# A change to a kernel

A Trainium2 kernel in raw Bass. Each change is traced through the code before it is run; then its result is given, and at the end why.

## The inputs

From the reference program:

~~~python
kernel_name = 'mk_gnn_ffn_d2_gnn_r8_2bf898'
~~~

The reference program's inputs, by name, type and shape:

~~~text
x: float32 [6250, 256]
src: int32 [106250]
dst: int32 [106250]
edge_attr_3: float32 [106250, 3]
L0_gnn_W: float32 [256, 256]
L0_gnn_a_src: float32 [8, 32]
L0_gnn_a_dst: float32 [8, 32]
L0_gnn_edge_W: float32 [256, 3]
L0_gnn_edge_b: float32 [256]
L0_gnn_bias: float32 [256]
L0_ffn_W_fx: float32 [256, 512]
L0_ffn_b_fx: float32 [512]
L0_ffn_W_x: float32 [256, 512]
L0_ffn_b_x: float32 [512]
L0_ffn_W_slice: float32 [64, 64]
L0_ffn_b_slice: float32 [64]
L0_ffn_W_q: float32 [64, 64]
L0_ffn_W_k: float32 [64, 64]
L0_ffn_W_v: float32 [64, 64]
L0_ffn_W_out: float32 [512, 256]
L0_ffn_b_out: float32 [256]
L0_ffn_temperature: float32 [1, 8, 1, 1]
L1_gnn_W_u: float32 [8, 256]
L1_gnn_b_u: float32 [8]
L1_gnn_W_v: float32 [8, 256]
L1_ffn_Wr: float32 [256, 8]
L1_ffn_br: float32 [8]
L1_ffn_ln_g: float32 [8, 256]
L1_ffn_ln_b: float32 [8, 256]
L1_ffn_W1: float32 [8, 256, 1024]
L1_ffn_b1: float32 [8, 1024]
L1_ffn_W2: float32 [8, 1024, 256]
L1_ffn_b2: float32 [8, 256]
~~~

## The kernel

This version passes the check below. Parts that the changes do not touch are left out, as marked.

~~~python
import numpy as np
import concourse.bass as bass
from concourse import mybir
from contextlib import ExitStack
F32 = mybir.dt.float32
BF16 = mybir.dt.bfloat16
I32 = mybir.dt.int32
ALU = mybir.AluOpType
ACT = mybir.ActivationFunctionType
AX = mybir.AxisListType.X
N = 6250
E = 106250
# ... lines 13 to 16 left out
NT = N // P
EP = E // P
Q = 128
QT = -(-N // Q)
NPAD = QT * Q
QL = N - (QT - 1) * Q
# ... lines 23 to 34 left out
X = 8
HID = 1024
MT = 106
# ... lines 38 to 43 left out
    def link(self, ins, wait=True):
# ... lines 45 to 48 left out
    def wait(self, n=None):
# ... lines 50 to 56 left out
def over(ap, axis, n):
    a = ap.unsqueeze(axis)
    shape = list(a.shape)
    shape[axis] = n
    return a.broadcast_to(shape)
def peeled(eng, n, body):
    body(0, True)
    with eng.Fori(1, n) as u:
        body(u, False)
class Mem:
    def __init__(self, nc, stack):
        self.nc, self.stack, self.sems = nc, stack, []
        stack.callback(self.clear)
    def clear(self):
        if self.sems:
            self.nc.clear_and_free_semaphores(self.sems)
            self.nc.all_engine_barrier()
    def sb(self, name, shape, dt=F32):
        return self.stack.enter_context(self.nc.sbuf_tensor(name, shape, dt))
    def ps(self, name, shape, dt=F32):
        return self.stack.enter_context(self.nc.psum_tensor(name, shape, dt))
    def sem(self, name):
        self.sems.append(self.nc.alloc_semaphore(name))
        return self.sems[-1]
class Norm:
# ... lines 82 to 87 left out
    def statistics(self, eng, v, x):
        n = self.unroll
        with eng.Fori(0, self.nt // n) as u:
# ... lines 91 to 111 left out
def sort_nodes(nc, K, ins, dr):
    with ExitStack() as stack:
        m = Mem(nc, stack)
# ... lines 115 to 117 left out
def prepare(nc, K, ins, dr, kept):
    with ExitStack() as stack:
        m = Mem(nc, stack)
# ... lines 121 to 133 left out
        R = 5
# ... lines 135 to 146 left out
        x_in = m.sem("p_x_in"); e_in = m.sem("p_e_in"); w_in = m.sem("p_w_in"); d_in = m.sem("p_d_in")
# ... lines 148 to 150 left out
        idx_ok = m.sem("p_idx_ok"); landed = [m.sem(f"p_landed{r}") for r in range(R)]
# ... lines 152 to 154 left out
        with nc.Block() as block:
            @block.sync
            def _(sp):
                sp.dma_start(dst0[:], ins["dst"].rearrange("(p e) -> p e", p=P)[:, 0:1], allow_slow_non_contiguous=True).then_inc(d_in, 16)
                sp.dma_start(x[:], ins["x"].rearrange("(p t) c -> p t c", t=NT)).then_inc(x_in, 16)
# ... lines 160 to 165 left out
                sp.dma_start(dr["rows0"][N:NPAD, :], zrow[:]).then_inc(misc_out, 16)
# ... lines 167 to 174 left out
            def _(pool):
# ... lines 176 to 207 left out
                def gather(u, r):
                    pool.wait_ge(idx_ok, u * R + (r + 1))
                    pool.sem_inc(pace, 1)
                    pool.indirect_dma_start(out=drow[:, r, :], out_offset=None, in_=dview,
                                            in_offset=bass.IndirectOffsetOnAxis(ap=idx[r][:, 0:1], axis=0)
                                            ).then_inc(landed[r], 16)
                with pool.Fori(0, NT // R) as u:
# ... lines 215 to 217 left out
            def _(dve):
# ... lines 219 to 221 left out
                dve.wait_ge(d_in, 16)
# ... lines 223 to 234 left out
                dve.wait_ge(x_in, 16)
# ... lines 236 to 243 left out
                for r in range(R):
                    v.tensor_copy(idx[r][:], blk_i[:, r:r + 1]).then_inc(idx_ok, 1)
                def count(u, r, more):
# ... lines 247 to 251 left out
                    if more:
                        v.tensor_copy(idx[r][:], blk_i[:, bass.ds(t + R, 1)]).then_inc(idx_ok, 1)
                    return last
                with dve.Fori(0, NT // R - 1) as u:
# ... lines 256 to 287 left out
def order(nc, K, dr, kept):
    with ExitStack() as stack:
        m = Mem(nc, stack)
        x, row, wx, RB = kept.x, kept.row, kept.wx, kept.RB
        rstd, nbias = kept.norm.rstd, kept.norm.nbias
        W = 2 * RB
# ... lines 294 to 308 left out
        R = 5
# ... lines 310 to 329 left out
        rows0 = dr["rows0"][0:N, :].rearrange("(p t) c -> p t c", t=NT)
        cols = [(a, min(a + 8, NT)) for a in range(0, NT, 8)]
        with nc.Block() as block:
            @block.sync
            def _(sp):
# ... lines 335 to 337 left out
                with sp.Fori(0, NT // W) as u:
                    for r in range(W):
                        sp.wait_ge(row_ok, W * u + (r + 1))
                        sp.dma_start(rows0[:, bass.ds(W * u + r, 1), :].rearrange("p a c -> p (a c)"), row[:, r % RB, :]).then_inc(row_out[r % RB], 16)
# ... lines 342 to 346 left out
                sp.dma_start(K["pt"][:], dr["noderec"].rearrange("(t q) c -> q t c", q=Q)).then_inc(pt_in, 16)
# ... lines 348 to 375 left out
            def _(pool):
                pool.iota(rec[:, :, 0], pattern=[[1, NT]], base=0, channel_multiplier=NT).then_inc(iota_ok, 1)
                def scatter(u, r):
                    pool.wait_ge(ready, u * R + (r + 1))
                    pool.sem_inc(pace, 1)
                    pool.indirect_dma_start(out=dr["noderec"], out_offset=bass.IndirectOffsetOnAxis(ap=idx[r][:, 0:1], axis=0),
                                            in_=srow[r][:], in_offset=None).then_inc(sent[r], 16)
                with pool.Fori(0, NT // R) as u:
# ... lines 384 to 386 left out
            def _(dve):
# ... lines 388 to 409 left out
                ch.link(v.reduce_sum(posf[:], rank[:], axis=AX))
# ... lines 411 to 421 left out
                v.tensor_copy(K["rp"][:], K["pt"][:, :, 1])
                v.tensor_copy(K["deg"][:], K["pt"][:, :, 2]).then_inc(deg_ok, 1)
                dve.wait_ge(dT_ok, 1)
                ch.link(v.reduce_max(dmax[:], pD[:], axis=AX))
# ... lines 426 to 434 left out
                v.tensor_copy(K["wt"][:, 0:QT], pC[:, 1, 0:QT])
                v.tensor_scalar(tail[:, 0:1], pC[:, 0, QT:QT + 1], 3.0, None, ALU.add)
                ch.link(v.tensor_scalar(tail[:, 2:3], pC[:, 1, QT:QT + 1], 4.0, None, ALU.add))
                v.tensor_scalar(tail[:, 1:2], tail[:, 0:1], 2, None, ALU.arith_shift_right)
                ch.link(v.tensor_scalar(K["wt"][:, QT + 1:QT + 2], tail[:, 2:3], 2, None, ALU.arith_shift_right))
                v.tensor_scalar(K["ct"][:, QT + 1:QT + 2], tail[:, 1:2], -2.0, None, ALU.add)
                v.tensor_scalar(K["wt"][:, QT:QT + 1], K["wt"][:, QT + 1:QT + 2], 4.0, None, ALU.mult)
                ch.link(v.tensor_scalar(K["ct"][:, QT:QT + 1], tail[:, 1:2], 4.0, None, ALU.mult))
                v.tensor_scalar(K["lt"][:], K["ct"][:, 1:QT + 1], -1.0, None, ALU.add)
            @block.tensor
            def _(pe):
                t_ = nc.tensor
                pe.wait_ge(hot_ok, 1)
                for j, (a, b) in enumerate(cols):
                    w = (b - a) * NB
                    h = hot[:, a:b, :].rearrange("p t b -> p (t b)")
                    if j:
                        pe.wait_ge(taken, j)
                    t_.matmul(pR[:, 0:w], K["tri"][0:P, 0:P], h, start=True, stop=True)
                    t_.matmul(pTt[:, 0:w], K["ones"][0:P, 0:P], h, start=True, stop=True).then_inc(mm_ok, 1)
                def turn(t, b):
                    pe.wait_ge(xn_ok, t + 1)
                    for k in range(2):
                        last = t_.transpose(pT[b][:, k, 0:P], xn[:, b, k * 128:(k + 1) * 128], K["ident"][0:P, 0:P])
                    last.then_inc(t_ok, 1)
                def product(t, b, early):
                    pe.wait_ge(xnT_ok, t + 1)
                    if not early:
                        pe.sem_inc(pace, 1)
                        pe.wait_ge(row_ok, t - 1)
                    for k in range(2):
                        last = t_.matmul(pH[b][:, 0:D + 2 * H], xnT[:, b, k, :], wx[:, k, :], start=(k == 0), stop=(k == 1))
                    last.then_inc(h_ok, 1)
                def group(u, first, last_group):
                    for r in range(W):
                        if r < W - 1 or not last_group:
                            turn(W * u + (r + 1), (r + 1) % 2)
                        product(W * u + r, r % 2, first and r < 2)
                turn(0, 0)
                paired(pe, NT // W, group)
                pe.wait_ge(deg_ok, 1)
                t_.transpose(pD[:], K["deg"][:], K["ident"][:]).then_inc(dT_ok, 1)
                pe.wait_ge(cnt_ok, 1)
                t_.matmul(pC[0:1, 0, 0:QT + 1], cf[:], K["tri"][0:QT, 0:QT + 1], start=True, stop=True)
# ... lines 479 to 485 stand in the diff
    widx = m.sb("x_widx", [Q, B], I32)
    y = m.sb("x_y", [Q, 1])
    last_e = m.sb("x_last_e", [Q, 1])
    back = m.sb("x_back", [Q, 1])
    left = m.sb("x_left", [Q, 1])
# ... lines 491 to 497 stand in the diff
    def of_tile(eng, t):
        return (eng.value_load(K["wt"][0:1, bass.ds(t, 1)], min_val=0, max_val=WMAX - 1),
                eng.value_load(K["wt"][0:1, bass.ds(t + 1, 1)], min_val=1, max_val=WMAX))
    with nc.Block() as block:
        @block.gpsimd
        def _(pool):
# ... lines 504 to 512 stand in the diff
                if not (isinstance(f, int) and f < B):
                    pool.wait_ge(put, 16 * (f - B + 1))
# ... lines 515 to 529 stand in the diff
            act.wait_ge(const_ok, 2)
            with act.Fori(0, QT) as t:
                lo, hi = of_tile(act, t)
                act.wait_ge(ych, lo + t + 1)
                act.sem_inc(pace, 1)
                s.activation(y[:], K["y0"][:, bass.ds(t, 1)], ACT.Relu).then_inc(ych, 1)
                with act.Fori(lo, hi) as f:
                    act.wait_ge(masked, f + 1)
                    act.sem_inc(pace, 1)
                    act.wait_ge(ych, f + t + 2)
                    act.sem_inc(pace, 1)
                    s.activation(widx[:, bass.ds(f % B, 1)], y[:], ACT.Identity, bias=last_e[:], scale=-1.0).then_inc(idx_ok, 1)
                    s.activation(y[:], y[:], ACT.Relu, bias=back[:]).then_inc(ych, 1)
        @block.vector
        def _(dve):
            v = nc.vector
            v.memset(left[:], 0.0).then_inc(och, 1)
            v.memset(mk[:], 0.0).then_inc(masked, B)
            with dve.Fori(0, QT) as t:
                lo, hi = of_tile(dve, t)
                dve.wait_ge(och, lo + t + 1)
                dve.sem_inc(pace, 1)
                v.tensor_copy(left[:], K["deg"][:, bass.ds(t, 1)])
                v.tensor_copy(dcur[:], K["ct"][0:1, bass.ds(t, 1)]).then_inc(och, 1)
                with dve.Fori(lo, hi) as f:
                    dve.wait_ge(och, t + f + 2)
                    dve.sem_inc(pace, 1)
                    dve.wait_ge(win_ok, f + 1)
                    dve.sem_inc(pace, 1)
                    v.tensor_copy(dest[:, bass.ds(f % B, 1)], dcur[:])
                    v.tensor_scalar(mk[:], K["iota64"][:, 0:WIN * C], left[:], float(N), ALU.is_ge, ALU.mult).then_inc(mch, 1)
                    v.tensor_scalar(dcur[:], dcur[:], float(WIN), None, ALU.add)
                    v.tensor_scalar(left[:], left[:], -float(WIN * C), None, ALU.add).then_inc(och, 1)
                    dve.wait_ge(mch, f + 1)
                    dve.sem_inc(pace, 1)
                    src = win[:, bass.ds(f % B, 1), :, 0].rearrange("p a e -> p (a e)")
                    v.tensor_tensor(src, src, mk[:], ALU.max).then_inc(masked, 1)
        @block.sync
        def _(sp):
            n = fourth(sp)
            def store(u, first):
                for b in range(B):
                    f = B * u + b
                    sp.wait_ge(win_in[b], 16 * u + 16)
                    sp.sem_inc(win_ok, 1)
                    sp.wait_ge(masked, f + B + 1)
                    sp.sem_inc(pace, 1)
                    to = sp.value_load(dest[0:1, b:b + 1], min_val=0, max_val=CMAX - WIN)
                    if not (first and b == 0):
                        sp.wait_ge(put, 16 * f)
                    sp.dma_start(dr["slots"][bass.ds(to, WIN), :, :].rearrange("a q c -> q a c"),
                                 win[:, b, :, :].rearrange("p (a e) c -> p a (e c)", a=WIN)).then_inc(put, 16)
            peeled(sp, n, store)
            sp.wait_ge(put, 16 * B * n)
            sp.sem_inc(pace, 1)
def graph(nc, K, ins, dr, layer):
    first_layer = layer == 0
    rows_d, xk = dr[f"rows{layer}"], K["x"]
    L = f"g{layer}_"
    MW = D + H
    with ExitStack() as stack:
        m = Mem(nc, stack)
# ... lines 592 to 598 stand in the diff
        msg = m.sb(L + "msg", [Q, 2, C, MW])
        al = m.sb(L + "al", [Q, 2, (C + 1) * H])
        dd = m.sb(L + "dd", [Q, 2, (C + 1) * H])
        cs = m.sb(L + "cs", [Q, 2, H])
        accs = m.sb(L + "accs", [Q, 2, MW])
        den = m.sb(L + "den", [Q, H])
        accf = m.sb(L + "accf", [Q, MW])
        pA = m.ps(L + "pA", [Q, 2, 512])
        pp = m.ps(L + "pp", [Q, 512])
        if first_layer:
            LW = HD + 2
            ew = m.sb(L + "ew", [128, C, D])
            prod = m.sb(L + "prod", [Q, 2, C * H, LW])
            recT = m.sb(L + "recT", [128, 2, Q])
            pE = m.ps(L + "pE", [Q, 2, C * D])
            pRT = m.ps(L + "pRT", [REC, 512])
        else:
            sdst = K["sdst"]
            fin = m.sb(L + "fin", [Q, D])
        S = lambda n: m.sem(L + n)
# ... lines 619 to 625 stand in the diff
        def bounds(eng, t):
            return (eng.value_load(K["ct"][0:1, bass.ds(t, 1)], min_val=0, max_val=CMAX - 2 * WIN),
                    eng.value_load(K["lt"][0:1, bass.ds(t, 1)], min_val=2, max_val=CMAX - WIN))
        def by_tile(eng, body, end):
            def tile(t, lo, last):
                body(t, lo, True, False, False)
                with eng.Fori(lo + 1, last) as i:
                    body(t, i, False, False, False)
                body(t, last, False, True, isinstance(t, int) and t == QT - 1)
                return last
            tile(0, 0, bounds(eng, 0)[1])
            with eng.Fori(1, QT - 1) as t:
                tile(t, *bounds(eng, t))
            end(tile(QT - 1, *bounds(eng, QT - 1)))
        with nc.Block() as block:
            @block.sync
            def _(sp):
                n2 = groups(sp, K)
                if first_layer:
                    sp.wait_ge(w_zero, 2)
                    for j in range(C):
                        sp.dma_start(ew[4 * j + 1:4 * j + 4, j, :], ins["L0_gnn_edge_WT"]).then_inc(w_in, 16)
                        sp.dma_start(ew[REC:REC + 1, j, :], ins["L0_gnn_edge_b"].unsqueeze(0)).then_inc(w_in, 16)
# ... lines 649 to 665 stand in the diff
                        sp.sem_inc(pace, 1)
                else:
                    for r in range(R):
                        relay(n2 + 1, r)
# ... lines 670 to 687 stand in the diff
                                                    ).then_inc(rows_in[r], 16)
# ... lines 689 to 695 stand in the diff
                    gather(u, False)
            @block.tensor
            def _(pe):
                t_ = nc.tensor
                n2 = groups(pe, K)
                def transpose(u, r):
                    first = isinstance(u, int) and u == 0 and r == 0
                    u, r = u + r // R, r % R
                    pe.wait_ge(rec_in[r], 16 * u + 16)
                    if not first:
                        pe.sem_inc(pace, 1)
                        pe.wait_ge(recT_ok, 4 * u + r)
                    t_.transpose(pRT[:, 0:Q], recs[:, r, :], K["ident"][:]).then_inc(recT_ps, 1)
                def encode(i, b, early):
                    pe.wait_ge(recT_ok, i + 1)
                    if not early:
                        pe.sem_inc(pace, 1)
                        pe.wait_ge(enc_free, i - 1)
                    for c in range(0, C * D, 512):
                        last = t_.matmul(pE[:, b, c:c + 512], recT[:, b, :], ew[:].rearrange("p c d -> p (c d)")[:, c:c + 512], start=True, stop=True)
                    last.then_inc(enc_ok, 1)
                def aggregate(i, b, first):
                    pe.wait_ge(msg_ok, i + 1)
                    pe.sem_inc(pace, 1)
                    if not first:
                        pe.wait_ge(acc_ok, i)
                        pe.sem_inc(pace, 1)
                    for j in range(C):
                        t_.matmul(pA[:, b, 0:MW], K["ident"][:], msg[:, b, j, :], start=(j == 0), stop=False)
                    pe.wait_ge(acc_ok, i + 1)
                    t_.matmul(pA[:, b, 0:MW], K["ident"][:], accs[:, b, :], start=False, stop=True).then_inc(agg_ok, 1)
                def group(u, first):
                    for r in range(R):
                        i = 4 * u + r
                        if first_layer:
                            encode(i + 2, r % 2, False)
                            transpose(u, r + 3)
                        if not (first and r == 0):
                            aggregate(i - 1, (r - 1) % 2, first and r == 1)
                pe.wait_ge(w_zero, 3)
                t_.matmul(pA[:, 1, 0:MW], K["ident"][:], accs[:, 0, :], start=True, stop=True).then_inc(agg_ok, 1)
                if first_layer:
                    pe.wait_ge(w_in, 32 * C)
                    transpose(0, 0)
                    transpose(0, 1)
                    encode(0, 0, True)
                    transpose(0, 2)
                    encode(1, 1, True)
                peeled(pe, n2 + 2, group)
                aggregate(4 * n2 + 7, 1, False)
            @block.scalar
            def _(act):
                s = nc.scalar
                def record(i, b, early):
                    act.wait_ge(recT_ps, i + 1)
                    act.sem_inc(pace, 1)
                    if not early:
                        act.wait_ge(enc_ok, i - 1)
# ... lines 754 to 759 stand in the diff
                        act.wait_ge(dd_ok, i - 1)
                        act.sem_inc(pace, 1)
                    to = prod[:, bass.ds(i % 2, 1), :, :].rearrange("p a (c h) w -> p (a c) h w", h=H)
                    s.activation(to[:, :, :, HD], rows[:, bass.ds(i % R, 1), :, D:D + H].rearrange("p a c w -> p (a c) w"), ACT.Copy)
                    s.activation(to[:, :, :, HD + 1], over(row_of(dall[:, bass.ds(t, 1), D + H:RW]), 1, C), ACT.Copy).then_inc(lane_ok, 1)
                def body(t, i, opens, closes, ends):
                    start = isinstance(i, int) and i == 0
                    b2 = bass.ds(i % 2, 1)
                    act.wait_ge(dd_ok, i + 1)
                    act.sem_inc(pace, 1)
                    if not start:
                        act.wait_ge(agg_ok, i)
                        act.sem_inc(pace, 1)
                    d_ = row_of(dd[:, b2, :])
                    s.activation(by_chunk_head(msg[:, b2, :, :])[:, :, :, HD], d_[:, 0:C * H].rearrange("p (c h) -> p c h", h=H), ACT.Exp)
                    s.activation(pp[:, 0:C * H], d_[:, 0:C * H], ACT.Exp).then_inc(pp_ok, 1)
                    if not opens:
                        s.activation(row_of(cs[:, b2, :]), d_[:, C * H:], ACT.Exp).then_inc(cs_ok, 1)
                    if first_layer and not ends:
                        lanes(t + 1 if closes else t, i + 1, start)
                    if first_layer:
                        record(i + 3, bass.ds((i + 1) % 2, 1), False)
                    act.wait_ge(agg_ok, i + 1)
                    act.sem_inc(pace, 1)
                    of, to = row_of(pA[:, bass.ds((i + 1) % 2, 1), 0:MW]), row_of(accs[:, b2, :])
                    if opens:
                        s.activation(accf[:], of, ACT.Copy).then_inc(cs_ok, 1)
                        s.activation(to, of, ACT.Copy, scale=0.0).then_inc(acc_ok, 1)
                    else:
                        act.wait_ge(cs_ok, i + 1)
                        act.sem_inc(pace, 1)
                        of, to = by_head(of), by_head(to)
                        for h in range(H):
                            last = s.activation(to[:, h, :], of[:, h, :], ACT.Copy, scale=row_of(cs[:, b2, h:h + 1]))
                        last.then_inc(acc_ok, 1)
                if first_layer:
                    act.wait_ge(w_zero, 3)
                    record(0, 0, True)
                    record(1, 1, True)
                    record(2, 0, False)
                    lanes(0, 0, True)
                by_tile(act, body, lambda n: None)
            @block.vector
            def _(dve):
                v = nc.vector
                NL = 3
                v.memset(al[:], 0.0).then_inc(w_zero, 1)
                if first_layer:
                    v.memset(recT[:], 1.0)
                    v.memset(ew[:], 0.0).then_inc(w_zero, 1)
                v.memset(accs[:], 0.0).then_inc(w_zero, 1 if first_layer else 2)
# ... lines 811 to 816 stand in the diff
                    to = prod[:, b2, :, 0:HD].rearrange("p a (c h) w -> p (a c) h w", h=H)
                    v.scalar_tensor_tensor(to, row_of(pE[:, b2, :]).rearrange("p (c h w) -> p c h w", c=C, h=H), 0.0,
                                           over(by_head(row_of(dall[:, bass.ds(t, 1), 0:D])), 1, C), ALU.max, ALU.mult).then_inc(enc_free, 1)
                def messages(i):
                    b2, b4 = bass.ds(i % 2, 1), bass.ds(i % R, 1)
                    dve.wait_ge(pp_ok, i + 1)
                    dve.sem_inc(pace, 1)
                    if first_layer:
                        to, of, by = by_chunk_head(msg[:, b2, :, :])[:, :, :, 0:HD], by_chunk_head(rows[:, b4, :, 0:D]), over(heads(pp[:, 0:C * H]), 3, HD)
                    else:
                        chans = lambda ap: ap.rearrange("p a c (w h) -> p (a c) w h", h=H)
                        to, of, by = chans(msg[:, b2, :, 0:D]), chans(rows[:, b4, :, 0:D]), over(heads(pp[:, 0:C * H]), 2, HD)
                    v.tensor_tensor(to, of, by, ALU.mult).then_inc(msg_ok, 1)
                def finish(t, got):
                    fc = Chain(dve, fch, (2 if first_layer else 3) * t)
                    fc.link(v.tensor_scalar(den[:], by_head(got)[:, :, HD], 1e-10, None, ALU.max))
                    fc.link(v.reciprocal(den[:], den[:]))
                    if first_layer:
                        to = row_of(dall[:, bass.ds(t, 1), 0:D])
                        v.tensor_tensor(by_head(to), by_head(got)[:, :, 0:HD], over(den[:], 2, HD), ALU.mult)
                    else:
                        fc.link(v.tensor_tensor(heads(fin[:]), heads(got[:, 0:D]), over(den[:], 1, HD), ALU.mult))
                        to = row_of(xk[:, bass.ds(t, 1), :])
                        v.tensor_tensor(to, to, fin[:], ALU.add).then_inc(x_ok, 1)
                def body(t, i, opens, closes, ends):
                    start = isinstance(i, int) and i == 0
                    b2, o2 = bass.ds(i % 2, 1), bass.ds((i + 1) % 2, 1)
                    ch = Chain(dve, cch, i * NL)
                    alb = row_of(al[:, b2, :])
                    mnb = row_of(al[:, o2, C * H:])
                    sc = alb[:, 0:C * H]
                    if first_layer:
                        dve.wait_ge(enc_free, i + 1)
                        dve.sem_inc(pace, 1)
                        dve.wait_ge(lane_ok, i + 1)
                        dve.sem_inc(pace, 1)
                        ch.link(v.reduce_sum(sc, prod[:, b2, :, :].rearrange("p a g w -> p (a g) w"), axis=AX), wait=False)
                    else:
                        dve.wait_ge(rows_ok, i + 1)
                        dve.sem_inc(pace, 1)
                        ch.link(v.tensor_tensor(heads(sc), rows[:, bass.ds(i % R, 1), :, D:D + H].rearrange("p a c w -> p (a c) w"),
                                                over(row_of(sdst[:, bass.ds(t, 1), :]), 1, C), ALU.add), wait=False)
                    if not start:
                        messages(i - 1)
# ... lines 861 to 863 left out
                    ch.link(v.reduce_max(mnb, alb[:, 0:n * H].rearrange("p (c h) -> p h c", h=H), axis=AX))
                    v.tensor_tensor(heads(row_of(dd[:, b2, :])[:, 0:n * H]), heads(alb[:, 0:n * H]), over(mnb, 1, n), ALU.subtract).then_inc(dd_ok, 1)
                    assert ch.n == NL, ch.n
                    if first_layer and not ends:
                        products(t + 1 if closes else t, i + 1)
                    if closes and not (isinstance(t, int) and t == 0):
                        dve.wait_ge(cs_ok, i)
                        dve.sem_inc(pace, 1)
                        finish(t - 1, accf[:])
                def end(i):
                    messages(i)
                    dve.wait_ge(agg_ok, i + 2)
                    dve.sem_inc(pace, 1)
                    finish(QT - 1, row_of(pA[:, bass.ds(i % 2, 1), 0:MW]))
                if first_layer:
                    products(0, 0)
                by_tile(dve, body, end)
        if first_layer:
            with nc.Block() as block:
                @block.vector
                def _(dve):
                    dve.wait_ge(x_in, 16 * QT)
                    nc.vector.tensor_tensor(xk[:], xk[:], dall[:, :, 0:D], ALU.add).then_inc(x_ok, 1)
                    dve.wait_ge(x_ok, 1)
def paired(eng, n, body):
    body(0, True, False)
    with eng.Fori(1, n - 1) as u:
        body(u, False, False)
    body(n - 1, False, True)
def slice_ffn(nc, K, ins, dr):
    with ExitStack() as stack:
        m = Mem(nc, stack)
# ... lines 896 to 909 left out
        with ExitStack() as s2:
            m2 = Mem(nc, s2)
            T = lambda n: m2.sem("f0_" + n)
# ... lines 913 to 920 left out
            x_in = T("x_in"); w_in = T("w_in")
            bxb_ok = T("bxb_ok"); w_ok = T("w_ok"); vch = T("vch"); stats = T("stats"); sq = T("sq"); done = T("done")
            with nc.Block() as block:
                @block.sync
                def _(sp):
                    sp.dma_start(bias[:], ins["L0_gnn_bias"].unsqueeze(0).broadcast_to([Q, D])).then_inc(x_in, 16)
# ... lines 927 to 952 left out
                def _(dve):
                    v = nc.vector
                    ch = Chain(dve, vch)
                    dve.wait_ge(x_in, 16)
# ... lines 957 to 973 left out
        with ExitStack() as s2:
            m2 = Mem(nc, s2)
            T = lambda n: m2.sem("f1_" + n)
            XB, W = 6, 6
# ... lines 978 to 988 left out
            zeroed = T("zeroed"); z_out = T("z_out")
            one = T("one"); xn_ok = T("xn_ok"); t_ok = T("t_ok"); xnT_ok = T("xnT_ok"); lg_ok = T("lg_ok"); sub_ok = T("sub_ok")
            exp_ok = T("exp_ok"); sw_ok = T("sw_ok"); s_ok = T("s_ok"); swT_ok = T("swT_ok"); fch = T("fch"); bch = T("bch"); pace = T("pace"); tok = T("tok")
            g3 = lambda ap: ap.rearrange("p (h g) -> p h g", h=FH)
            with nc.Block() as block:
# ... lines 994 to 1005 left out
                def _(pe):
                    t_ = nc.tensor
                    def turn(u, r):
                        pe.wait_ge(xn_ok, W * u + (r + 1))
                        if not (isinstance(u, int) and u == 0 and r == 0):
# ... lines 1011 to 1023 left out
                    def group(u, first, last_group):
                        for r in range(W + 1 if last_group else W):
# ... lines 1026 to 1031 left out
                            q = QL if ends else Q
# ... lines 1033 to 1086 left out
                def _(dve):
                    v = nc.vector
                    v.memset(xn[:, :, D:D + 1], 1.0).then_inc(one, 1)
                    def front(u, r, early):
# ... lines 1091 to 1098 left out
                        ch.link(v.reduce_max(top[:, b, :], g3(lg[:, b, :]), axis=AX))
                        v.tensor_tensor(g3(lg[:, b, :]), g3(lg[:, b, :]), over(top[:, b, :], 2, G), ALU.subtract).then_inc(sub_ok, 1)
                    def back(u, r, early):
# ... lines 1102 to 1105 left out
                        ch.link(v.reduce_sum(den[:, b, :], g3(lg[:, b, :]), axis=AX))
# ... lines 1107 to 1121 left out
        with ExitStack() as s2:
            m2 = Mem(nc, s2)
            T = lambda n: m2.sem("f2_" + n)
# ... lines 1125 to 1141 left out
            toP = T("toP"); toV = T("toV"); vch = T("vch"); exp_in = T("exp_in"); exp_out = T("exp_out")
            g3 = lambda ap: ap.rearrange("p (h g) -> p h g", h=FH)
            hs = lambda h: slice(h * G, (h + 1) * G)
            with nc.Block() as block:
# ... lines 1146 to 1189 left out
                def _(dve):
# ... lines 1191 to 1208 left out
                    ch.link(v.reduce_max(red[:], g3(pq[:]), axis=AX))
                    v.tensor_tensor(g3(at[:]), g3(pq[:]), over(red[:], 2, G), ALU.subtract).then_inc(exp_in, 1)
                    dve.wait_ge(exp_out, 1)
                    ch.link(v.reduce_sum(red[:], g3(at[:]), axis=AX))
# ... lines 1213 to 1222 left out
        with ExitStack() as s2:
            m2 = Mem(nc, s2)
            T = lambda n: m2.sem("f3_" + n)
# ... lines 1226 to 1231 left out
            RB, W = 6, 6
# ... lines 1233 to 1236 left out
            w_in = T("w_in"); init = T("init"); swb_ok = T("swb_ok"); y_ok = T("y_ok"); y_used = T("y_used"); vch = T("vch"); pace = T("pace")
            stats = T("stats"); sq = T("sq"); rst = T("rst"); xn_ok = T("xn_ok"); t_ok = T("t_ok"); xnT_ok = T("xnT_ok"); u_ok = T("u_ok")
            row_ok = T("row_ok"); row_out = [T(f"row_out{j}") for j in range(RB)]; copied = T("copied")
            with nc.Block() as block:
# ... lines 1241 to 1248 left out
                def _(pool):
# ... lines 1250 to 1258 left out
                    with pool.Fori(1, NU) as u:
# ... lines 1260 to 1262 left out
                    for t in range(QT):
                        q = QL if t == QT - 1 else Q
                        pool.wait_ge(row_ok, t + 1)
                        pool.indirect_dma_start(out=dr["rows1"], out_offset=bass.IndirectOffsetOnAxis(ap=K["pt"][0:q, t, 0:1], axis=0),
                                                in_=row[0:q, t % RB, :], in_offset=None).then_inc(row_out[t % RB], 16)
# ... lines 1268 to 1270 left out
                def _(pe):
# ... lines 1272 to 1283 left out
                    with pe.Fori(1, NU) as u:
# ... lines 1285 to 1334 left out
                def _(dve):
# ... lines 1336 to 1346 left out
                    with dve.Fori(0, NU) as u:
# ... lines 1348 to 1373 left out
def experts(nc, K, ins, dr, out):
    with ExitStack() as stack:
        m = Mem(nc, stack)
# ... lines 1377 to 1381 left out
        with ExitStack() as s2:
            m2 = Mem(nc, s2)
            T = lambda n: m2.sem("e0_" + n)
            x3 = K["x"]
            xt = m2.sb("e0_xt", [Q, QT, D])
            R = 4
# ... lines 1388 to 1410 left out
            own = m2.sb("e0_own", [1, MT, X])
# ... lines 1412 to 1421 left out
            w_in = T("w_in"); x_out = T("x_out"); iotas = T("iotas")
            vch = T("vch"); stats1 = T("stats1"); sq1 = T("sq1"); rst1 = T("rst1"); stats2 = T("stats2"); sq2 = T("sq2"); rst2 = T("rst2")
            xt_ok = T("xt_ok"); t_ok = T("t_ok"); xtT_ok = T("xtT_ok"); g_ok = T("g_ok"); g_used = T("g_used"); pace = T("pace")
            both_ok = T("both_ok"); r_ok = T("r_ok"); e_in = T("e_in"); e_out = T("e_out"); row_ok = T("row_ok"); idx_ok = T("idx_ok")
            sent = [T(f"sent{r}") for r in range(R)]
            with nc.Block() as block:
# ... lines 1428 to 1435 left out
                def _(pe):
# ... lines 1437 to 1462 left out
                    t_.matmul(pR[:, F:F + X], K["tri"][0:QL, :], both[0:QL, QT - 1, :], start=True, stop=True)
                    t_.matmul(pC[:, 0:F], K["ones"][:], full, start=True, stop=True)
                    t_.matmul(pC[:, F:F + X], K["ones"][0:QL, :], both[0:QL, QT - 1, :], start=True, stop=True).then_inc(r_ok, 1)
# ... lines 1466 to 1509 left out
                def _(dve):
# ... lines 1511 to 1524 left out
                    with dve.Fori(0, NU) as u:
# ... lines 1526 to 1532 left out
                    for k in range(2):
                        ch.link(v.reduce_max(best[k][:], src[:], axis=AX))
# ... lines 1535 to 1548 left out
                    for k in range(2):
                        v.tensor_copy(goals[:, k, :, 0], K["pt"][:, :, 0])
# ... lines 1551 to 1559 left out
                    ch.link(v.reduce_sum(cnt[:], tot[:], axis=AX))
# ... lines 1561 to 1568 left out
                    for k in range(2):
                        ch.link(v.tensor_tensor(tmp[:], rank[:], hot[k][:], ALU.mult))
                        ch.link(v.reduce_sum(posf[:], tmp[:], axis=AX))
                        ch.link(v.tensor_copy(pos[k][:], posf[:]))
                    def index(u, r, first):
# ... lines 1574 to 1579 left out
                        v.tensor_copy(xrow[:, r, :, D:XW], goals[:, :, bass.ds(t, 1), :].rearrange("p k a c -> p k (a c)")).then_inc(idx_ok, 1)
# ... lines 1581 to 1585 left out
                    ch.link(v.tensor_tensor(own[:], over(iota_t[:], 2, X), over(ends[0:1, :], 1, MT), ALU.is_ge))
                    ch.link(v.reduce_sum(ownf[:], own[:], axis=AX))
# ... lines 1588 to 1593 left out
                def _(pool):
                    pool.iota(iota_e[:], pattern=[[1, X]], base=0, channel_multiplier=0, allow_small_or_imprecise_dtypes=True).then_inc(iotas, 1)
                    pool.iota(iota_t[:], pattern=[[1, MT]], base=0, channel_multiplier=0, allow_small_or_imprecise_dtypes=True).then_inc(iotas, 1)
                    for t in range(QT):
                        q = QL if t == QT - 1 else Q
                        pool.indirect_dma_start(out=dr["x3"], out_offset=bass.IndirectOffsetOnAxis(ap=K["pt"][0:q, t, 0:1], axis=0),
                                                in_=x3[0:q, t, :], in_offset=None).then_inc(x_out, 16)
                    def scatter(u, r, q):
                        pool.wait_ge(idx_ok, u * R + (r + 1))
# ... lines 1603 to 1605 left out
                        for k in range(2):
                            pool.indirect_dma_start(out=dr["xs"], out_offset=bass.IndirectOffsetOnAxis(ap=idx[r][k][0:q, 0:1], axis=0),
                                                    in_=xrow[0:q, r, k, :], in_offset=None).then_inc(sent[r], 16)
                    with pool.Fori(0, QT // R) as u:
                        for r in range(R):
                            scatter(u, r, Q)
                    scatter(QT // R, 0, QL)
# ... lines 1613 to 1615 left out
        with ExitStack() as s2:
            m2 = Mem(nc, s2)
            T = lambda n: m2.sem("e1_" + n)
# ... lines 1619 to 1634 left out
            w_in = T("w_in"); x_in = [T("x_in0"), T("x_in1")]; xT_ps = T("xT_ps"); xT_ok = T("xT_ok"); h_ok = T("h_ok"); g_ok = T("g_ok")
            hT_ps = T("hT_ps"); hT_ok = T("hT_ok"); y_ok = T("y_ok"); ys_ok = T("ys_ok"); y_out = T("y_out"); sch = T("sch"); pace = T("pace")
            goal_in = T("goal_in"); b_in = T("b_in"); hb_ok = T("hb_ok"); ab_in = T("ab_in")
            last_pair = lambda eng: eng.value_load(owner[0:1, MT:MT + 1], min_val=LEAST // 2 - 2, max_val=MT // 2 - 2) + 1
            def pairs_of_tiles(eng, n, body):
                body(0, True, False)
                with eng.Fori(1, n) as u:
                    body(u, False, False)
                body(n, False, True)
            with nc.Block() as block:
                @block.sync
                def _(sp):
                    def load(u, b):
                        sp.dma_start(xs[:, b, :], dr["xs"].rearrange("(t q) c -> t q c", q=Q)[bass.ds(2 * u + b, 1), :, 0:D].rearrange("a q c -> (a q) c")).then_inc(x_in[b], 16)
# ... lines 1649 to 1653 left out
                    def step(u, first):
                        for b in range(2):
                            sp.wait_ge(xT_ps, 2 * u + (b + 1))
                            sp.sem_inc(pace, 1)
                            load(u + 1, b)
                    peeled(sp, n, step)
                @block.gpsimd
                def _(pool):
                    n = last_pair(pool)
                    pool.dma_start(goal[:], dr["xs"][:, D:XW].rearrange("(t q) o -> q t o", q=Q), allow_slow_non_contiguous=True).then_inc(goal_in, 16)
                    def add(u, first):
                        for b in range(2):
# ... lines 1666 to 1671 left out
                            pool.indirect_dma_start(out=dr["x3"], out_offset=bass.IndirectOffsetOnAxis(ap=goal_b[b][:, 0:1], axis=0),
                                                    in_=ys[:, b, :], in_offset=None, compute_op=ALU.add).then_inc(y_out, 16)
# ... lines 1674 to 1677 left out
                def _(pe):
# ... lines 1679 to 1681 left out
                    def rows_turn(u, b):
                        t = 2 * u + b
                        pe.wait_ge(x_in[b], 16 * u + 16)
                        if not (isinstance(t, int) and t == 0):
# ... lines 1686 to 1690 left out
                    def hidden(t, b, e):
                        pe.wait_ge(xT_ok, t + 1)
                        if not (isinstance(t, int) and t == 0):
# ... lines 1694 to 1700 left out
                    def units_turn(t, b):
                        pe.wait_ge(g_ok, t + 1)
                        if not (isinstance(t, int) and t == 0):
# ... lines 1704 to 1708 left out
                    def outputs(t, b, e):
                        pe.wait_ge(hT_ok, t + 1)
                        if not (isinstance(t, int) and t < 2):
# ... lines 1712 to 1734 left out
                def _(act):
# ... lines 1736 to 1741 left out
                    def affine(t, b):
                        e = act.value_load(owner[0:1, bass.ds(t, 1)], min_val=0, max_val=X - 1)
                        act.wait_ge(xT_ps, t + 1)
                        if not (isinstance(t, int) and t < 2):
# ... lines 1746 to 1765 left out
                def _(dve):
# ... lines 1767 to 1771 left out
                    def biased(t, b):
                        e = expert(t)
                        dve.wait_ge(h_ok, t + 1)
                        if not (isinstance(t, int) and t < 2):
# ... lines 1776 to 1800 left out
        with ExitStack() as s2:
            m2 = Mem(nc, s2)
            o_out = m2.sem("e2_o_out")
            B, W = 6, 6144
            part = lambda ap, g: ap[g * (W // B):(g + 1) * (W // B), :].rearrange("(p t) c -> p (t c)", p=128)
            with nc.Block() as block:
                @block.sync
                def _(sp):
                    for g in range(0, B, 2):
                        sp.dma_start(part(out, g), part(dr["x3"], g)).then_inc(o_out, 16)
                    sp.dma_start(out[W:N, :], dr["x3"][W:N, :]).then_inc(o_out, 16)
                    sp.wait_ge(o_out, 16 * (B + 1))
                @block.scalar
                def _(act):
                    for g in range(1, B, 2):
                        act.dma_start(part(out, g), part(dr["x3"], g)).then_inc(o_out, 16)
                    act.wait_ge(o_out, 16 * (B + 1))
def layouts(inputs):
    T = np.ascontiguousarray
    return {
        "L0_gnn_WT": T(np.asarray(inputs["L0_gnn_W"]).T),
        "L0_gnn_edge_WT": T(np.asarray(inputs["L0_gnn_edge_W"]).T),
        "L1_gnn_WuT": T(np.asarray(inputs["L1_gnn_W_u"]).T),
        "L1_gnn_WvT": T(np.asarray(inputs["L1_gnn_W_v"]).T),
        "L0_ffn_WxT": T(np.asarray(inputs["L0_ffn_W_x"]).T),
    }
def program(nc, ins, out):
    with ExitStack() as stack:
        m = Mem(nc, stack)
        K = {"ident": m.sb("k_ident", [128, 128]), "tri": m.sb("k_tri", [128, 128]), "ones": m.sb("k_ones", [128, 128]),
             "iota64": m.sb("k_iota64", [128, NB]), "padrec": m.sb("k_padrec", [NPAD - N, 4], I32), "pt": m.sb("k_pt", [Q, QT, 4], I32), "rp": m.sb("k_rp", [Q, QT]),
# ... lines 1832 to 1835 left out
        dr = {"rows0": scratch("rows0", (NPAD, RW)), "rows1": scratch("rows1", (NPAD, RW)),
# ... lines 1837 to 1865 left out
~~~

## The check

Each version is built for the chip and then run in the instruction-level simulator with its race detector on. The run must end, and the outputs must be finite and agree with the reference within bounds. A version can fail by a data race, a semaphore race, a deadlock, NaN or inf, wrong values, a read of memory that it has not written, or a refusal by the build. The simulator fills memory that was never written with NaN and refuses most reads of bytes that still belong to an earlier tile. The race detector takes semaphore waits and drains, with what follows from them, as order. Queue order serves between TensorE's matmuls and transposes, except in the row-tile case below; on another engine it does not order a compute instruction's write after an earlier compute instruction's read, whatever the distance. It also counts as data races, when nothing orders them, two engines on one PSUM bank and 32-partition quadrant, reads included; two matmuls from different row tiles of one tiling mode into one bank and quadrant; and two Pool instructions in which different Q7 cores both read or both write the same 16 partitions, the cores being counted from each operand's start partition. A wait on an engine's compute instruction covers its earlier compute instructions. Most reads of SBUF or PSUM bytes last written under another tensor's name are refused, padding included.

## Change 1, to the kernel above

~~~diff
--- before.py
+++ after.py
@@ -479,7 +479,7 @@
                 t_.matmul(pC[0:1, 1, 0:QT + 1], wf[:], K["tri"][0:QT, 0:QT + 1], start=True, stop=True).then_inc(pre_ok, 1)
 def groups(eng, K):
     return eng.value_load(K["ct"][0:1, QT + 1:QT + 2], min_val=1, max_val=CMAX // 4 - 4)
-def windows(nc, K, dr, m, dall):
+def windows(nc, K, dr, m):
     T = lambda n: m.sem("x_" + n)
     B = 4
     win = m.sb("x_win", [Q, B, WIN * C, 4], I32)
@@ -491,7 +491,7 @@
     mk = m.sb("x_mk", [Q, WIN * C])
     dcur = m.sb("x_dcur", [1, 1], I32)
     dest = m.sb("x_dest", [1, B], I32)
-    const_ok = T("const_ok"); d_in = T("d_in"); idx_ok = T("idx_ok"); win_in = [T(f"win_in{b}") for b in range(B)]; win_ok = T("win_ok")
+    const_ok = T("const_ok"); idx_ok = T("idx_ok"); win_in = [T(f"win_in{b}") for b in range(B)]; win_ok = T("win_ok")
     masked = T("masked"); put = T("put"); pace = T("pace"); och = T("och"); mch = T("mch"); ych = T("ych")
     LATE = (QT - 1) // B
     fourth = lambda eng: eng.value_load(K["wt"][0:1, QT + 1:QT + 2], min_val=LATE + 1, max_val=WMAX // B)
@@ -504,9 +504,6 @@
             pool.memset(last_e[:], float(E - 1)).then_inc(const_ok, 1)
             pool.memset(back[:], -float(WIN * C)).then_inc(const_ok, 1)
             pool.memset(y[:], 0.0).then_inc(ych, 1)
-            def own_rows(t):
-                pool.indirect_dma_start(out=dall[:, t, :], out_offset=None, in_=dr["rows0"],
-                                        in_offset=bass.IndirectOffsetOnAxis(ap=K["pt"][:, t, 0:1], axis=0)).then_inc(d_in, 16)
             def edges(f, b):
                 pool.wait_ge(idx_ok, f + 1)
                 pool.sem_inc(pace, 1)
@@ -515,15 +512,11 @@
                     pool.sem_inc(pace, 1)
                 pool.indirect_dma_start(out=win[:, b, :, :].rearrange("p e c -> p (e c)"), out_offset=None, in_=dr["rec"],
                                         in_offset=bass.IndirectOffsetOnAxis(ap=widx[:, b:b + 1], axis=0)).then_inc(win_in[b], 16)
-            for t in range(B * LATE):
-                own_rows(t)
-                edges(t, t % B)
-            for t in range(B * LATE, QT):
-                own_rows(t)
-            with pool.Fori(LATE, fourth(pool)) as u:
+            for b in range(B):
+                edges(b, b)
+            with pool.Fori(1, fourth(pool)) as u:
                 for b in range(B):
                     edges(B * u + b, b)
-            pool.wait_ge(d_in, 16 * QT)
         @block.scalar
         def _(act):
             s = nc.scalar
@@ -592,7 +585,7 @@
         if first_layer:
             dall = m.sb(L + "dall", [Q, QT, RW])
             with ExitStack() as s2:
-                windows(nc, K, dr, Mem(nc, s2), dall)
+                windows(nc, K, dr, Mem(nc, s2))
         R = 4
         recs = m.sb(L + "recs", [Q, R, REC])
         rows = m.sb(L + "rows", [Q, R, C, RW])
@@ -619,7 +612,7 @@
         rec_in = [S(f"rec_in{r}") for r in range(R)]; rows_in = [S(f"rows_in{r}") for r in range(R)]
         rows_ok = S("rows_ok"); w_in = S("w_in"); w_zero = S("w_zero"); pace = S("pace"); cch = S("cch"); fch = S("fch")
         recT_ps = S("recT_ps"); recT_ok = S("recT_ok"); enc_ok = S("enc_ok"); enc_free = S("enc_free"); lane_ok = S("lane_ok")
-        dd_ok = S("dd_ok"); pp_ok = S("pp_ok"); cs_ok = S("cs_ok"); msg_ok = S("msg_ok"); acc_ok = S("acc_ok"); agg_ok = S("agg_ok"); x_in = S("x_in"); x_zero = S("x_zero"); x_ok = S("x_ok")
+        dd_ok = S("dd_ok"); pp_ok = S("pp_ok"); cs_ok = S("cs_ok"); msg_ok = S("msg_ok"); acc_ok = S("acc_ok"); agg_ok = S("agg_ok"); x_in = S("x_in"); x_zero = S("x_zero"); d_in = [S(f"d_in{r}") for r in range(R)]; d_ok = S("d_ok"); x_ok = S("x_ok")
         row_of = lambda ap: ap.rearrange("p a h -> p (a h)")
         by_head = lambda ap: ap.rearrange("p (h w) -> p h w" if first_layer else "p (w h) -> p h w", h=H)
         by_chunk_head = lambda ap: ap.rearrange("p a c (h w) -> p (a c) h w" if first_layer else "p a c (w h) -> p (a c) h w", h=H)
@@ -649,17 +642,25 @@
                 def load(u, r):
                     sp.dma_start(recs[:, r, :], dr["slots"][bass.ds(4 * u + r, 1), :, :].rearrange("a q c -> (a q) c").bitcast(F32)).then_inc(rec_in[r], 16)
                 def relay(u, r):
+                    if first_layer and isinstance(u, int) and 4 * u + r < QT:
+                        sp.wait_ge(d_in[r], 16 * (u + 1))
+                        sp.sem_inc(d_ok, 1)
                     sp.wait_ge(rows_in[r], 16 * C * (u + 1))
                     sp.sem_inc(rows_ok, 1)
                 for r in range(R):
                     load(0, r)
-                with sp.Fori(0, n2 + (2 if first_layer else 1)) as u:
+                def step(u):
                     for r in range(R):
                         relay(u, r)
                         if first_layer:
                             sp.wait_ge(recT_ps, 4 * u + (r + 1))
                             sp.sem_inc(pace, 1)
                         load(u + 1, r)
+                ahead = -(-QT // 4) if first_layer else 0
+                for u in range(ahead):
+                    step(u)
+                with sp.Fori(ahead, n2 + (2 if first_layer else 1)) as u:
+                    step(u)
                 if first_layer:
                     for r in range(R):
                         sp.wait_ge(rec_in[r], 16 * (n2 + 3))
@@ -670,18 +671,24 @@
             @block.gpsimd
             def _(pool):
                 n2 = groups(pool, K)
+                def own_rows(t):
+                    pool.indirect_dma_start(out=dall[:, t, :], out_offset=None, in_=rows_d,
+                                            in_offset=bass.IndirectOffsetOnAxis(ap=K["pt"][:, t, 0:1], axis=0)).then_inc(d_in[t % R], 16)
                 def own(t, q):
                     pool.indirect_dma_start(out=xk[0:q, t, :], out_offset=None, in_=ins["x"],
                                             in_offset=bass.IndirectOffsetOnAxis(ap=K["pt"][0:q, t, 0:1], axis=0)).then_inc(x_in, 16)
                 def gather(u, first):
                     for r in range(R):
-                        if first_layer and isinstance(u, int) and 4 * u + r < QT:
-                            own(4 * u + r, QL if 4 * u + r == QT - 1 else Q)
                         pool.wait_ge(rec_in[r], 16 * u + 16)
                         pool.sem_inc(pace, 1)
                         if not first:
                             pool.wait_ge(msg_ok, 4 * (u - 1) + (r + 1))
                             pool.sem_inc(pace, 1)
+                        f = 4 * u + r if first_layer and isinstance(u, int) else 2 * QT
+                        if f < QT:
+                            own_rows(f)
+                        elif f < 2 * QT:
+                            own(f - QT, QL if f == 2 * QT - 1 else Q)
                         for j in range(C):
                             pool.indirect_dma_start(out=rows[:, r, j, :], out_offset=None, in_=rows_d,
                                                     in_offset=bass.IndirectOffsetOnAxis(ap=recs[:, r, 4 * j:4 * j + 1].bitcast(I32), axis=0)
@@ -689,7 +696,7 @@
                 if first_layer:
                     nc.gpsimd.memset(xk[:, QT - 1, :], 0.0).then_inc(x_zero, 1)
                     pool.wait_ge(x_zero, 1)
-                ahead = -(-QT // 4) if first_layer else 1
+                ahead = -(-2 * QT // 4) if first_layer else 1
                 for u in range(ahead):
                     gather(u, u == 0)
                 with pool.Fori(ahead, n2 + 2) as u:
@@ -754,6 +761,8 @@
                         act.sem_inc(pace, 1)
                     s.activation(row_of(recT[0:REC, b, :]) if not isinstance(b, int) else recT[0:REC, b, :], pRT[:, 0:Q], ACT.Copy).then_inc(recT_ok, 1)
                 def lanes(t, i, early):
+                    act.wait_ge(d_ok, t + 1)
+                    act.sem_inc(pace, 1)
                     act.wait_ge(rows_ok, i + 1)
                     act.sem_inc(pace, 1)
                     if not early:
@@ -811,6 +820,8 @@
                 dve.wait_ge(w_zero, 3)
                 heads = lambda ap: ap.rearrange("p (c h) -> p c h", h=H)
                 def products(t, i):
+                    dve.wait_ge(d_ok, t + 1)
+                    dve.sem_inc(pace, 1)
                     dve.wait_ge(enc_ok, i + 1)
                     dve.sem_inc(pace, 1)
                     b2 = bass.ds(i % 2, 1)
~~~

### Trace

1. Hunks in order.
- `windows` loses its `dall` parameter.
- `windows` loses semaphore `d_in`.
- Its `own_rows` (gather from `rows0` into `dall[:, t, :]`) goes.
- The pool loop becomes `edges(b, b)` for b in 0..3, then `Fori(1, fourth(pool))`. The final `wait_ge(d_in, 16 * QT)` goes.
- The call site changes.
- `graph` gains `d_in[0..3]` and `d_ok`.
- SP: `relay` waits `d_in[r]` and increments `d_ok`. `step` is unrolled for `ahead` trips, then a Fori.
- Pool: `own_rows` runs in `gather`, for f < QT. `own` moves to QT <= f < 2*QT, after the waits. `ahead` grows.
- ACT `lanes` and DVE `products` each wait on `d_ok`.

2. Constants. N = 6250 and Q = 128, so QT = 49 and QL = 106. LATE = 48//4 = 12. The SP `ahead` is -(-49//4) = 13. The pool's is -(-98//4) = 25, since the minus binds to the 2 first.

3. Does `windows` still issue the same window gathers? Before, f = 0..47 in Python, then u from 12. Now f = 0..3, then u from 1 up to `fourth`. Both cover 0..4*fourth-1. For f = 0..3 the guard `isinstance(f, int) and f < B` skips the `put` wait. At u = 1, b = 0 the wait is `put` >= 16*(4-4+1) = 16, the first store out of slot 0. Every later f takes the same formula. The totals match SP's `peeled(sp, n, store)`.

4. Which waits left with the removed block? Only `d_in` >= 784, which covered the `dall` gathers, and those left too. The window gathers are still awaited by `sp.wait_ge(win_in[b], 16 * u + 16)`, and `put` by SP's last wait. No printed reader of `dall` lies in `windows`.

5. Does every tile of `dall` get written? `gather(u)` has integer u = 0..24, so f = 0..99. f = 0..48 gives `own_rows(0..48)`. f = 49..97 gives `own(0..48)`, and f = 97 = 2*QT-1 takes QL rows. f = 98 and 99 do neither. In the Fori u is no int, so f = 98 and both branches are false; layer 1 behaves the same way. `x_in` receives 49*16, matching `wait_ge(x_in, 16 * QT)`.

6. Can the unrolled trips overrun the real count? `groups` has min_val 1, while the pool now always does 25 trips before `Fori(25, n2 + 2)`. n2 must be at least 24. The width of a slot is C records on 128 nodes. `pE` is [Q, 2, C*D] beside `pA` (2 banks), `pp` (1) and `pRT` (1), which leaves 4 banks. With D = 256, as the two 128-column transposes suggest, C is at most 4. 106250 edges over 128*4 per slot is at least 208 slots, about 52 groups. So 25 < n2 + 2, and SP's 13 is smaller still. The total trips are unchanged.

7. Can a later gather fill `d_in[r]` before an earlier one has landed? The Trainium skill's DMA page warns that two DMAs in flight on one semaphore make an intermediate count meaningless. For slot r, `own_rows(4(u+1)+r)` sits behind `pool.wait_ge(rec_in[r], 16 * (u+1) + 16)`. That count needs `load(u + 1, r)`, which SP issues after `relay(u, r)`, whose first line waits `d_in[r]` >= 16*(u+1). Trip 0: tile 0 makes `d_in[0]` 16, SP sees 16, then loads; only then can tile 4 start. Middle, u = 6: tile 24 is awaited at 112 before tile 28 exists. Last: tile 48 is u = 12, r = 0, awaited at 208. At most one is in flight per semaphore, so each threshold has one meaning.

8. Does SP reach all 49 relays with an integer u? `step(u)` runs u = 0..12, and 4u+r < 49 holds through u = 12, r = 0. `d_ok` ends at 49. In the Fori the `isinstance` test drops the block. Layer 1 has `ahead` 0, and the block is skipped by `first_layer` there, in the final `relay(n2 + 1, r)` too.

9. Readers. ACT `lanes(t, i)` reads `dall[:, t, D + H:RW]` after `d_ok` >= t+1; DVE `products` reads `dall[:, t, 0:D]` after the same. SP increments in tile order, so `d_ok` = t+1 means tiles 0..t landed. At the tile change the argument is `t + 1 if closes`, giving t+2. Tile 47 closing asks for 49, the final value; tile 48's `ends` skips a further call.

10. Could the new wait close a cycle? `d_ok` >= t+1 needs slot t relayed. A tile holds at least three slots by `lt` min 2, so slot t is no later than chunk i. For `lanes`, `rows_ok` >= i+1 already demands it. `products` had no rows wait, so it needs tracing. At start, `products(0, 0)` needs slot 0: SP waits `w_zero` 2, which DVE's memsets have given before its `w_zero` 3 wait. The load follows, then pool's `own_rows(0)` with `first` true and no `msg_ok` wait. No product is needed.

11. Later trips: the first change is at i >= 2, `products(1, i+1)` needing `d_ok` 2, so slot 1, also free of `msg_ok`. Generally slot t+1 needs `msg_ok` >= t-2, while DVE has done `messages(i-1)`, giving i. SP needs transposes only of slots before it. PE's first three depend on records 0 and 1, not on products; later, `transpose(u, r + 3)` follows `encode(i + 2)`, whose `enc_free` demand is i+1, already given for slots this old. The required slot lags the current chunk, so no cycle closes.

12. `finish(t - 1)` writes `dall[:, t-1, 0:D]` on DVE. Could the gather still be writing it? `products(t-1, ...)` waited for that tile's `d_ok` before. Pool writes only other tiles meanwhile. The last block's add over all of `dall` follows `products` at 49.

13. `xk`'s last tile is zeroed, `x_zero` awaited, and then `own(48)` comes at f = 97. The move only delays it; `x_in` is awaited in the last block. `rows0` is written in earlier phases and the neighbouring `rows` gathers read it in this same block.

14. New operands: the gather has the removed one's form, with `rows_d` equal to `dr["rows0"]` for layer 0. Five more semaphores, one removed from a freed scope; no SBUF growth. Lines writing `K["pt"]` for pad nodes are left out, but the index use is unchanged.

15. Weighing: no fault was found. The riskiest new access is `products` reading `dall[:, t, 0:D]` while later gathers run. It is closed by `dve.wait_ge(d_ok, t + 1)`, fed by `sp.wait_ge(d_in[r], 16 * (u + 1))`. The forecast is that the version passes.

Verdict before the run: it passes the check (chance of passing: 88 in 100).

### Result

The version passed the check. It also gave the right result on a Trainium2 chip.

## Why change 1 passed

A near version failed with a semaphore race:

~~~text
SemaphoreRace: Pool (I-2110) increments semaphore 127:g0_d_in from 16 to 32 and is not ordered after DVE (I-6014)'s wait for it >= 16, which can be met by Pool (I-2093) (incremented it to 16) and also by this update: on hardware the wait may pass after either.
~~~

From that version to this one:

~~~diff
--- before.py
+++ after.py
@@ -613,5 +613,5 @@
         rows_ok = S("rows_ok"); w_in = S("w_in"); w_zero = S("w_zero"); pace = S("pace"); cch = S("cch"); fch = S("fch")
         recT_ps = S("recT_ps"); recT_ok = S("recT_ok"); enc_ok = S("enc_ok"); enc_free = S("enc_free"); lane_ok = S("lane_ok")
-        dd_ok = S("dd_ok"); pp_ok = S("pp_ok"); cs_ok = S("cs_ok"); msg_ok = S("msg_ok"); acc_ok = S("acc_ok"); agg_ok = S("agg_ok"); x_in = S("x_in"); x_zero = S("x_zero"); d_in = S("d_in"); x_ok = S("x_ok")
+        dd_ok = S("dd_ok"); pp_ok = S("pp_ok"); cs_ok = S("cs_ok"); msg_ok = S("msg_ok"); acc_ok = S("acc_ok"); agg_ok = S("agg_ok"); x_in = S("x_in"); x_zero = S("x_zero"); d_in = [S(f"d_in{r}") for r in range(R)]; d_ok = S("d_ok"); x_ok = S("x_ok")
         row_of = lambda ap: ap.rearrange("p a h -> p (a h)")
         by_head = lambda ap: ap.rearrange("p (h w) -> p h w" if first_layer else "p (w h) -> p h w", h=H)
@@ -643,9 +643,12 @@
                     sp.dma_start(recs[:, r, :], dr["slots"][bass.ds(4 * u + r, 1), :, :].rearrange("a q c -> (a q) c").bitcast(F32)).then_inc(rec_in[r], 16)
                 def relay(u, r):
+                    if first_layer and isinstance(u, int) and 4 * u + r < QT:
+                        sp.wait_ge(d_in[r], 16 * (u + 1))
+                        sp.sem_inc(d_ok, 1)
                     sp.wait_ge(rows_in[r], 16 * C * (u + 1))
                     sp.sem_inc(rows_ok, 1)
                 for r in range(R):
                     load(0, r)
-                with sp.Fori(0, n2 + (2 if first_layer else 1)) as u:
+                def step(u):
                     for r in range(R):
                         relay(u, r)
@@ -654,4 +657,9 @@
                             sp.sem_inc(pace, 1)
                         load(u + 1, r)
+                ahead = -(-QT // 4) if first_layer else 0
+                for u in range(ahead):
+                    step(u)
+                with sp.Fori(ahead, n2 + (2 if first_layer else 1)) as u:
+                    step(u)
                 if first_layer:
                     for r in range(R):
@@ -666,5 +674,5 @@
                 def own_rows(t):
                     pool.indirect_dma_start(out=dall[:, t, :], out_offset=None, in_=rows_d,
-                                            in_offset=bass.IndirectOffsetOnAxis(ap=K["pt"][:, t, 0:1], axis=0)).then_inc(d_in, 16)
+                                            in_offset=bass.IndirectOffsetOnAxis(ap=K["pt"][:, t, 0:1], axis=0)).then_inc(d_in[t % R], 16)
                 def own(t, q):
                     pool.indirect_dma_start(out=xk[0:q, t, :], out_offset=None, in_=ins["x"],
@@ -672,4 +680,9 @@
                 def gather(u, first):
                     for r in range(R):
+                        pool.wait_ge(rec_in[r], 16 * u + 16)
+                        pool.sem_inc(pace, 1)
+                        if not first:
+                            pool.wait_ge(msg_ok, 4 * (u - 1) + (r + 1))
+                            pool.sem_inc(pace, 1)
                         f = 4 * u + r if first_layer and isinstance(u, int) else 2 * QT
                         if f < QT:
@@ -677,9 +690,4 @@
                         elif f < 2 * QT:
                             own(f - QT, QL if f == 2 * QT - 1 else Q)
-                        pool.wait_ge(rec_in[r], 16 * u + 16)
-                        pool.sem_inc(pace, 1)
-                        if not first:
-                            pool.wait_ge(msg_ok, 4 * (u - 1) + (r + 1))
-                            pool.sem_inc(pace, 1)
                         for j in range(C):
                             pool.indirect_dma_start(out=rows[:, r, j, :], out_offset=None, in_=rows_d,
@@ -754,5 +762,5 @@
                     s.activation(row_of(recT[0:REC, b, :]) if not isinstance(b, int) else recT[0:REC, b, :], pRT[:, 0:Q], ACT.Copy).then_inc(recT_ok, 1)
                 def lanes(t, i, early):
-                    act.wait_ge(d_in, 16 * (t + 1))
+                    act.wait_ge(d_ok, t + 1)
                     act.sem_inc(pace, 1)
                     act.wait_ge(rows_ok, i + 1)
@@ -813,5 +821,5 @@
                 heads = lambda ap: ap.rearrange("p (c h) -> p c h", h=H)
                 def products(t, i):
-                    dve.wait_ge(d_in, 16 * (t + 1))
+                    dve.wait_ge(d_ok, t + 1)
                     dve.sem_inc(pace, 1)
                     dve.wait_ge(enc_ok, i + 1)
~~~

The easiest thing to break was letting a consumer take a `d_in` count while a later `own_rows` gather, ordered after neither the wait nor the increments that it counted, could still add to it. The near version did that. One `g0_d_in` took every gather, and DVE waited `16 * (t + 1)` on it. Pool issued each gather before its `rec_in[r]` and `msg_ok` waits. The message says I-2110 raises the semaphore from 16 to 32 unordered after DVE's wait for 16. That is likely tile 1 against `products(0, 0)`; ACT's like wait in `lanes` is not named.

The deciding rule is the one behind the message: an increment that could meet a wait without being counted by it must be ordered after that wait or after the increments that the wait counted. The Trainium skill's DMA page gives the chip's side: with two DMAs in flight on one semaphore, 16 does not prove that the first has landed.

Here tile t uses `d_in[t % R]`, and SP alone waits on it: `sp.wait_ge(d_in[r], 16 * (u + 1))`. SP then issues `load(u + 1, r)`, and Pool passes `pool.wait_ge(rec_in[r], 16 * u + 16)` before the next gather on that semaphore. ACT and DVE wait on `d_ok`, which SP raises in tile order. The unrolled SP trips keep `u` an integer, so all 49 tiles are relayed.

The trace in hindsight. The forecast was right. Step 7 decided it, with steps 8 and 9: one gather in flight per semaphore, 49 relays, consumers on `d_ok`.

Step 10's "A tile holds at least three slots by `lt` min 2" is wrong as drawn. `lt` is a cumulative last index, so 2 shows three slots for tile 0 alone; elsewhere separate `lo` and `last` bodies show at least two if distinct. Slot t still lies no later than chunk i.

Step 6's "the pool now always does 25 trips" holds only in the first layer; otherwise `ahead` is 1. That step also guessed D = 256 and C at most 4 from left-out constants. Step 14 left the pad-node writes open. The passing run does not show D or C, but for these inputs it settles that the unrolled trips fit and that the pad-node indices do no harm, as well as the deadlock doubt of steps 10 and 11.

To carry over. When indirect gathers move beside their consumers, check for each wait on a completion semaphore that a gather it does not count is ordered after that wait or after the increments that the wait counted, and follow that order through every relaying engine and load.
